# First raw-engine version of the whole fused layer: LayerNorm, selective-scan branch, gated FFN and residual, looped over the batch on five engines with hand-placed semaphores

A Trainium2 kernel in raw Bass, reviewed for correctness before it was run.

## The reference

~~~python
import numpy as np
import jax
import jax.numpy as jnp
def _softmax(x, axis=-1):
    return jax.nn.softmax(x, axis=axis)
def _gelu(x):
    return jax.nn.gelu(x, approximate=True)
def _silu(x):
    return jax.nn.silu(x)
def _sigmoid(x):
    return jax.nn.sigmoid(x)
def _layernorm(x, axis=-1, eps=1e-05):
    m = jnp.mean(x, axis=axis, keepdims=True)
    v = jnp.var(x, axis=axis, keepdims=True)
    return (x - m) / jnp.sqrt(v + eps)
def _scatter_add(tgt, idx, src, axis=0):
    return tgt.at[idx].add(src)
def _segment_sum(src, seg, n):
    return jax.ops.segment_sum(src, seg, n)
kernel_name = 'mk_recurrent_d1_jaxref_r8_84aeb4'
def setup_inputs(seed: int=0):
    np.random.seed(seed)
    _w = jnp.asarray
    def _L0_attn_setup():
        import jax, jax.numpy as jnp
        import numpy as np
        H = 512
        D = 1024
        N = 16
        K = 4
        R = 32
        BATCH = 1
        L = 256
        EPS = 1e-06
        def _rmsnorm(x, w):
            return x * jax.lax.rsqrt(jnp.mean(x * x, axis=-1, keepdims=True) + EPS) * w
        key = jax.random.key(seed)
        ks = jax.random.split(key, 10)
        s = 0.02
        return {'hidden_states': jax.random.normal(ks[0], (BATCH, L, H), jnp.float32), 'W_in': jax.random.normal(ks[1], (2 * D, H), jnp.float32) * s, 'conv_w': jax.random.normal(ks[2], (D, K), jnp.float32) * s, 'conv_b': jax.random.normal(ks[3], (D,), jnp.float32) * s, 'Wx': jax.random.normal(ks[4], (R + 2 * N, D), jnp.float32) * s, 'dt_ln_w': jnp.ones((R,), jnp.float32), 'b_ln_w': jnp.ones((N,), jnp.float32), 'c_ln_w': jnp.ones((N,), jnp.float32), 'Wdt': jax.random.normal(ks[5], (D, R), jnp.float32) * s, 'dt_bias': jax.random.normal(ks[6], (D,), jnp.float32) * s, 'A': -jnp.exp(jax.random.normal(ks[7], (D, N), jnp.float32) * 0.5), 'D_param': jnp.ones((D,), jnp.float32), 'W_out': jax.random.normal(ks[8], (H, D), jnp.float32) * s}
    _L0_attn_in = _L0_attn_setup()
    def _L0_ffn_setup():
        import jax, jax.numpy as jnp
        import numpy as np
        HIDDEN = 512
        INTER = 1376
        key = jax.random.key(seed)
        k0, k1, k2, k3 = jax.random.split(key, 4)
        scale_h = 1.0 / np.sqrt(HIDDEN)
        scale_i = 1.0 / np.sqrt(INTER)
        return {'x': jax.random.normal(k0, (4, 32, HIDDEN), dtype=jnp.float32), 'w_gate': jax.random.normal(k1, (INTER, HIDDEN), dtype=jnp.float32) * scale_h, 'w_up': jax.random.normal(k2, (INTER, HIDDEN), dtype=jnp.float32) * scale_h, 'w_down': jax.random.normal(k3, (HIDDEN, INTER), dtype=jnp.float32) * scale_i}
    _L0_ffn_in = _L0_ffn_setup()
    _d = {'L0_attn_hidden_states': _L0_attn_in['hidden_states'], 'L0_attn_W_in': _L0_attn_in['W_in'], 'L0_attn_conv_w': _L0_attn_in['conv_w'], 'L0_attn_conv_b': _L0_attn_in['conv_b'], 'L0_attn_Wx': _L0_attn_in['Wx'], 'L0_attn_dt_ln_w': _L0_attn_in['dt_ln_w'], 'L0_attn_b_ln_w': _L0_attn_in['b_ln_w'], 'L0_attn_c_ln_w': _L0_attn_in['c_ln_w'], 'L0_attn_Wdt': _L0_attn_in['Wdt'], 'L0_attn_dt_bias': _L0_attn_in['dt_bias'], 'L0_attn_A': _L0_attn_in['A'], 'L0_attn_D_param': _L0_attn_in['D_param'], 'L0_attn_W_out': _L0_attn_in['W_out'], 'L0_ffn_w_gate': _L0_ffn_in['w_gate'], 'L0_ffn_w_up': _L0_ffn_in['w_up'], 'L0_ffn_w_down': _L0_ffn_in['w_down']}
    _x0 = _d['L0_attn_hidden_states']
    _d['L0_attn_hidden_states'] = jax.random.normal(jax.random.fold_in(jax.random.key(seed), 1), (4, 512, 512), dtype=_x0.dtype)
    del _x0
    return _d
def reference(L0_attn_hidden_states, L0_attn_W_in, L0_attn_conv_w, L0_attn_conv_b, L0_attn_Wx, L0_attn_dt_ln_w, L0_attn_b_ln_w, L0_attn_c_ln_w, L0_attn_Wdt, L0_attn_dt_bias, L0_attn_A, L0_attn_D_param, L0_attn_W_out, L0_ffn_w_gate, L0_ffn_w_up, L0_ffn_w_down):
    def _L0_attn_ref(hidden_states, W_in, conv_w, conv_b, Wx, dt_ln_w, b_ln_w, c_ln_w, Wdt, dt_bias, A, D_param, W_out):
        import jax, jax.numpy as jnp
        import numpy as np
        H = 512
        D = 1024
        N = 16
        K = 4
        R = 32
        BATCH = 1
        L = 256
        EPS = 1e-06
        def _rmsnorm(x, w):
            return x * jax.lax.rsqrt(jnp.mean(x * x, axis=-1, keepdims=True) + EPS) * w
        proj = hidden_states @ W_in.T
        u, gate = jnp.split(proj, 2, axis=-1)
        x = jnp.transpose(u, (0, 2, 1))
        x = jax.lax.conv_general_dilated(x, conv_w[:, None, :], window_strides=(1,), padding=[(K - 1, 0)], dimension_numbers=('NCH', 'OIH', 'NCH'), feature_group_count=D)
        u = jax.nn.silu(jnp.transpose(x, (0, 2, 1)) + conv_b)
        ssm_p = u @ Wx.T
        dt, Bm, Cm = jnp.split(ssm_p, [R, R + N], axis=-1)
        dt = _rmsnorm(dt, dt_ln_w)
        Bm = _rmsnorm(Bm, b_ln_w)
        Cm = _rmsnorm(Cm, c_ln_w)
        delta = jax.nn.softplus(dt @ Wdt.T + dt_bias)
        def step(state, xs):
            d_t, B_t, C_t, u_t = xs
            dA = jnp.exp(d_t[..., None] * A)
            state = dA * state + (d_t * u_t)[..., None] * B_t[:, None, :]
            y_t = jnp.einsum('bdn,bn->bd', state, C_t)
            return (state, y_t)
        init = jnp.zeros((hidden_states.shape[0], D, N), hidden_states.dtype)
        xs = (jnp.swapaxes(delta, 0, 1), jnp.swapaxes(Bm, 0, 1), jnp.swapaxes(Cm, 0, 1), jnp.swapaxes(u, 0, 1))
        _, ys = jax.lax.scan(step, init, xs)
        y = jnp.swapaxes(ys, 0, 1) + u * D_param
        y = y * jax.nn.silu(gate)
        return y @ W_out.T
    def _L0_ffn_ref(x, w_gate, w_up, w_down):
        import jax, jax.numpy as jnp
        import numpy as np
        HIDDEN = 512
        INTER = 1376
        gate = jax.nn.silu(jnp.einsum('bsh,ih->bsi', x, w_gate))
        up = jnp.einsum('bsh,ih->bsi', x, w_up)
        return jnp.einsum('bsi,hi->bsh', gate * up, w_down)
    x = L0_attn_hidden_states
    xn = _layernorm(x, axis=-1)
    s = _L0_attn_ref(xn, L0_attn_W_in, L0_attn_conv_w, L0_attn_conv_b, L0_attn_Wx, L0_attn_dt_ln_w, L0_attn_b_ln_w, L0_attn_c_ln_w, L0_attn_Wdt, L0_attn_dt_bias, L0_attn_A, L0_attn_D_param, L0_attn_W_out)
    g = _silu(_L0_ffn_ref(xn, L0_ffn_w_gate, L0_ffn_w_up, L0_ffn_w_down))
    x = x + s * g
    return x
_drawn_inputs = setup_inputs
def setup_inputs(seed=0):
    import zlib
    import numpy as np
    out = dict(_drawn_inputs(seed))
    spreads = {'L0_attn_dt_ln_w': (1.0, 0.2),
     'L0_attn_b_ln_w': (1.0, 0.2),
     'L0_attn_c_ln_w': (1.0, 0.2),
     'L0_attn_D_param': (1.0, 0.2)}
    factors = {}
    for name, (base, spread) in spreads.items():
        noise = np.random.default_rng([zlib.crc32(name.encode()), seed]).standard_normal(out[name].shape)
        drawn = base * np.exp(spread * noise) if base else spread * noise
        out[name] = jnp.asarray(drawn.astype(out[name].dtype))
    for name, factor in factors.items():
        out[name] = (out[name] * factor).astype(out[name].dtype)
    return out
~~~

## The kernel

A first version; none has passed the check yet.

The kernel computes the whole layer in fp32 for one batch element per trip of a `Fori` loop that runs on every engine. Activations are held as [channel, time], so the convolution becomes shifted multiply-adds and the recurrence becomes `tensor_tensor_scan` over 32 (state, half) units, with a zero `dA` column restarting each channel row. Scan states are transposed on the PE so that C is a per-partition scalar, and the FFN matmuls are slotted between the units. `S` is shared by several phases to fit SBUF, and monotonic semaphores with batch-scaled targets order all engines.

~~~python
import numpy as np
import concourse.bass as bass
from concourse import mybir
from concourse.alu_op_type import AluOpType as ALU
from contextlib import ExitStack
NB, T, H, D, N, R, KC, I = 4, 512, 512, 1024, 16, 32, 4, 1376
P = 128
KH, KD, KI, TC = H // P, D // P, -(-I // P), T // P
HF = 2
JH = KD // HF
JQ = 2
QH = JH // JQ
UNITS = N * HF
F = R + 2 * N
LN_EPS, RMS_EPS = 1e-5, 1e-6
WD_RING, B_RING, S_RING = 3, 4, 3
def build(nc, x, w_in, w_out, w_x, w_dt, conv_w, conv_b, dt_b, a_par, d_par, ln_w, w_gu, w_dn, ident_d, out):
    fp32 = mybir.dt.float32
    ACT = mybir.ActivationFunctionType
    AX = mybir.AxisListType
    ctx = ExitStack()
    with ctx:
        def sb(name, shape):
            return ctx.enter_context(nc.sbuf_tensor("sb_" + name, shape, fp32))
        def sem(name):
            return ctx.enter_context(nc.semaphore(name))
        wout = sb("wout", [P, KD, H])
        wx = sb("wx", [P, KD, F])
        wdt = sb("wdt", [R, D])
        cw = sb("cw", [P, KD, KC])
        cb = sb("cb", [P, KD])
        dtb = sb("dtb", [P, KD])
        apar = sb("apar", [P, KD, N])
        dpar = sb("dpar", [P, KD])
        lnw = sb("lnw", [P, F])
        ident = sb("ident", [P, P])
        half = sb("half", [P, 3 * TC])
        win = sb("win", [P, KH, D])
        wgu = sb("wgu", [P, 2, 2, KH, P])
        wdn = sb("wdn", [P, WD_RING, H])
        xnT = sb("xnT", [P, KH, T])
        u = sb("u", [P, KD, T])
        delta = sb("delta", [P, KD, T])
        v = sb("v", [P, KD, T])
        nrm = sb("nrm", [P, TC, F])
        dtB = sb("dtB", [R + N, T])
        bb = sb("bb", [P, B_RING, T])
        dA = sb("dA", [P, S_RING, JQ, T])
        dBu = sb("dBu", [P, S_RING, JQ, T])
        h = sb("h", [P, 2, JH, T])
        yT = sb("yT", [P, TC, D])
        gffn = sb("gffn", [P, TC, H])
        S = sb("S", [P, KI, T])
        stats = sb("stats", [P, TC, 6])
        mv = sb("mv", [P, 3, TC])
        rstd = sb("rstd", [P, 2, TC])
        ms = sb("ms", [P, 3, TC, 3])
        xt = S[:, 0:TC, :]
        acc_r = [S[:, 4 + r, :] for r in range(2)]
        tmp_r = [S[:, 6 + r, :] for r in range(2)]
        ssm = S[:, 10, 0:TC * F].rearrange("p (c f) -> p c f", f=F)
        sg_r = [S[:, r, :] for r in range(2)]
        xres = S[:, 4:4 + TC, :]
        o_r = [S[:, 8 + r, :] for r in range(2)]
        pj = [ctx.enter_context(nc.psum_tensor(f"pj{i}", [P, T], fp32)) for i in range(4)]
        hT = [ctx.enter_context(nc.psum_tensor(f"hT{i}", [P, T], fp32)) for i in range(TC)]
        b_dram = nc.dram_tensor("b_rows", [N, T], fp32, kind="Internal").ap()
        const_in = sem("const_in")
        init_done = sem("init_done")
        x_in = sem("x_in")
        win_in = sem("win_in")
        ln_stat = sem("ln_stat")
        ln_aggr = sem("ln_aggr")
        ln_var = sem("ln_var")
        ln_rstd = sem("ln_rstd")
        xn_done = sem("xn_done")
        xT_ps = sem("xT_ps")
        xT_done = sem("xT_done")
        u_ps = sem("u_ps")
        tap0_done = sem("tap0_done")
        tap_done = sem("tap_done")
        ue_done = sem("ue_done")
        ur_done = sem("ur_done")
        u_done = sem("u_done")
        ssm_ps = sem("ssm_ps")
        sq_done = sem("sq_done")
        ms_done = sem("ms_done")
        mse_done = sem("mse_done")
        rms_done = sem("rms_done")
        nm_done = sem("nm_done")
        nrm_done = sem("nrm_done")
        dtT_ps = sem("dtT_ps")
        dtT_done = sem("dtT_done")
        b_out = sem("b_out")
        b_in = [sem(f"b_in{r}") for r in range(B_RING)]
        z_ps = sem("z_ps")
        sp_done = sem("sp_done")
        lin_done = sem("lin_done")
        del_done = sem("del_done")
        v_done = sem("v_done")
        dA_done = sem("dA_done")
        dBu_done = sem("dBu_done")
        scan_done = sem("scan_done")
        hT_ps = sem("hT_ps")
        y_done = sem("y_done")
        wgu_in = [sem(f"wgu_in{r}") for r in range(2)]
        wdn_in = [sem(f"wdn_in{r}") for r in range(WD_RING)]
        fg_ps = sem("fg_ps")
        fu_ps = sem("fu_ps")
        fe_done = sem("fe_done")
        fr_done = sem("fr_done")
        fs_done = sem("fs_done")
        f_done = sem("f_done")
        dn_used = sem("dn_used")
        ge_done = sem("ge_done")
        gr_done = sem("gr_done")
        g_done = sem("g_done")
        gt_ps = sem("gt_ps")
        yb_ps = sem("yb_ps")
        gte_done = sem("gte_done")
        gtr_done = sem("gtr_done")
        sg_done = sem("sg_done")
        yu_done = sem("yu_done")
        yg_done = sem("yg_done")
        o_ps = sem("o_ps")
        og_done = sem("og_done")
        o_done = sem("o_done")
        xr_in = sem("xr_in")
        out_dma = [sem(f"out_dma{r}") for r in range(2)]
        consts = [(wout, w_out), (wx, w_x), (wdt, w_dt), (cw, conv_w), (cb, conv_b), (dtb, dt_b),
                  (apar, a_par), (dpar, d_par), (ident, ident_d)]
        N_CONST = 16 * (len(consts) + 1)
        def ffn_slots(i):
            first_down = 2 * KI
            if i < first_down:
                return i // 2, i % 2, []
            share = [first_down + (t * (UNITS - first_down)) // KI for t in range(KI)]
            return None, None, [t for t in range(KI) if share[t] == i]
        block = ctx.enter_context(nc.Block())
        @block.sync
        def _(sp):
            for dst, src in consts:
                sp.dma_start(dst[:], src).then_inc(const_in, 16)
            sp.dma_start(lnw[:, :], ln_w.partition_broadcast(P)).then_inc(const_in, 16)
            with sp.Fori(0, NB) as b:
                sp.wait_ge(yg_done, b * KD)
                sp.wait_ge(sg_done, b * KD)
                sp.dma_start(xt, x[bass.ds(b, 1), :, :].rearrange("o (c p) h -> p (o c) h", p=P)).then_inc(x_in, 16)
                sp.dma_start(win[:, :, :], w_in[0]).then_inc(win_in, 16)
                sp.wait_ge(dn_used, b * KI)
                for t in range(2):
                    sp.dma_start(wgu[:, t % 2], w_gu[t]).then_inc(wgu_in[t % 2], 16)
                for t in range(WD_RING):
                    sp.dma_start(wdn[:, t, :], w_dn[t]).then_inc(wdn_in[t], 16)
                sp.wait_ge(dtT_done, b + 1)
                sp.dma_start(b_dram, dtB[R:R + N, :]).then_inc(b_out, 16)
                sp.wait_ge(b_out, (b + 1) * 16)
                for n in range(B_RING):
                    sp.dma_start(bb[:, n, :], b_dram[n, :].partition_broadcast(P)).then_inc(b_in[n], 16)
                sp.wait_ge(u_ps, (b + 1) * KD)
                sp.dma_start(win[:, :, :], w_in[1]).then_inc(win_in, 16)
                for n in range(N):
                    if n + B_RING < N:
                        sp.wait_ge(dBu_done, b * UNITS * QH + (n + 1) * HF * QH)
                        m = n + B_RING
                        sp.dma_start(bb[:, m % B_RING, :], b_dram[m, :].partition_broadcast(P)).then_inc(b_in[m % B_RING], 16)
                    if n + 2 < KI:
                        sp.wait_ge(fu_ps, b * KI + n + 1)
                        sp.dma_start(wgu[:, n % 2], w_gu[n + 2]).then_inc(wgu_in[n % 2], 16)
                for t in range(WD_RING, KI):
                    sp.wait_ge(dn_used, b * KI + t - WD_RING + 1)
                    sp.dma_start(wdn[:, t % WD_RING, :], w_dn[t]).then_inc(wdn_in[t % WD_RING], 16)
                sp.wait_ge(dn_used, (b + 1) * KI)
                sp.dma_start(xres, x[bass.ds(b, 1), :, :].rearrange("o (c p) h -> p (o c) h", p=P)).then_inc(xr_in, 16)
                for c in range(TC):
                    sp.wait_ge(o_done, b * TC + c + 1)
                    sp.dma_start(out[bass.ds(b, 1), c * P:(c + 1) * P, :].rearrange("o p h -> p (o h)"), o_r[c % 2]).then_inc(out_dma[c % 2], 16)
            for r in range(2):
                sp.wait_ge(out_dma[r], NB * TC * 8)
        @block.scalar
        def _(act):
            nc.scalar.preload_act_table_set("natural_log_exp_and_others")
            act.wait_ge(const_in, N_CONST)
            act.wait_ge(init_done, 3)
            with act.Fori(0, NB) as b:
                for k in range(KH):
                    act.wait_ge(xT_ps, b * KH + k + 1)
                    nc.scalar.copy(xnT[:, k, :], pj[k][:, :]).then_inc(xT_done, 1)
                for j in range(KD + 1):
                    if j < KD:
                        act.wait_ge(u_ps, b * KD + j + 1)
                        if j >= 2:
                            act.wait_ge(u_done, b * KD + j - 1)
                        nc.scalar.activation(acc_r[j % 2], pj[j % 4][:, :], ACT.Identity, bias=cb[:, j:j + 1],
                                             scale=cw[:, j, KC - 1:KC]).then_inc(tap0_done, 1)
                    if j > 0:
                        i = j - 1
                        act.wait_ge(tap_done, (b * KD + i + 1) * (KC - 1))
                        nc.scalar.activation(tmp_r[i % 2], acc_r[i % 2], ACT.Exp, scale=-1.0).then_inc(ue_done, 1)
                        act.wait_ge(ue_done, b * 2 * KD + 2 * i + 1)
                        nc.scalar.activation(tmp_r[i % 2], tmp_r[i % 2], ACT.Identity, bias=1.0).then_inc(ue_done, 1)
                act.wait_ge(ssm_ps, b + 1)
                p_ssm = pj[0][:, 0:TC * F].rearrange("p (c f) -> p c f", f=F)
                nc.scalar.activation(nrm[:, :, :], p_ssm, ACT.Square).then_inc(sq_done, 1)
                nc.scalar.copy(ssm[:, :, :], p_ssm).then_inc(sq_done, 1)
                act.wait_ge(dtT_ps, b + 1)
                nc.scalar.copy(dtB[:, :], pj[1][0:R + N, :]).then_inc(dtT_done, 1)
                for j in range(KD):
                    act.wait_ge(z_ps, b * KD + j + 1)
                    if j >= 2:
                        act.wait_ge(del_done, b * KD + j - 1)
                    a = acc_r[j % 2]
                    k = b * 3 * KD + 3 * j
                    nc.scalar.activation(a, pj[j % 4][:, :], ACT.Abs, bias=dtb[:, j:j + 1]).then_inc(sp_done, 1)
                    act.wait_ge(sp_done, k + 1)
                    nc.scalar.activation(a, a, ACT.Exp, scale=-1.0).then_inc(sp_done, 1)
                    act.wait_ge(sp_done, k + 2)
                    nc.scalar.activation(a, a, ACT.Ln, bias=1.0).then_inc(sp_done, 1)
                def silu_den(dst, src, done, count):
                    nc.scalar.activation(dst, src, ACT.Exp, scale=-1.0).then_inc(done, 1)
                    act.wait_ge(done, count + 1)
                    nc.scalar.activation(dst, dst, ACT.Identity, bias=1.0).then_inc(done, 1)
                for i in range(UNITS):
                    n, hf = i // HF, i % HF
                    for q in range(QH):
                        s = i * QH + q
                        if i == 0:
                            act.wait_ge(del_done, b * KD + (q + 1) * JQ)
                        elif i == 1:
                            act.wait_ge(del_done, b * KD + JH + (q + 1) * JQ)
                        if s >= S_RING:
                            act.wait_ge(scan_done, b * UNITS * QH + s - S_RING + 1)
                        for e in range(JQ):
                            j = hf * JH + q * JQ + e
                            last = nc.scalar.activation(dA[:, s % S_RING, e, 1:T], delta[:, j, 1:T], ACT.Exp,
                                                        scale=apar[:, j, n:n + 1])
                        last.then_inc(dA_done, 1)
                    if i >= 2 and i % 2 == 0 and (i - 2) // 2 < KI:
                        t = (i - 2) // 2
                        act.wait_ge(fg_ps, b * KI + t + 1)
                        if t >= TC:
                            act.wait_ge(fs_done, b * KI + t - TC + 1)
                        silu_den(gffn[:, t % TC, :], pj[2 * t % 4][:, :], fe_done, b * 2 * KI + 2 * t)
                act.wait_ge(dn_used, (b + 1) * KI)
                for c in range(TC):
                    if c == 0:
                        act.wait_ge(fs_done, (b + 1) * KI)
                    silu_den(gffn[:, c, :], pj[c][:, :], ge_done, b * 2 * TC + 2 * c)
                for j in range(KD):
                    act.wait_ge(gt_ps, b * KD + j + 1)
                    if j >= 2:
                        act.wait_ge(yg_done, b * KD + j - 1)
                    silu_den(sg_r[j % 2], pj[j % 2][:, :], gte_done, b * 2 * KD + 2 * j)
        @block.gpsimd
        def _(pool):
            pool.wait_ge(init_done, 3)
            with pool.Fori(0, NB) as b:
                pool.wait_ge(ln_var, b + 1)
                nc.gpsimd.tensor_tensor(rstd[:, 1, :], rstd[:, 0, :], half[:, 0:TC], ALU.pow).then_inc(ln_rstd, 1)
                for j in range(KD):
                    pool.wait_ge(ur_done, b * KD + j + 1)
                    nc.gpsimd.tensor_tensor(u[:, j, :], acc_r[j % 2], tmp_r[j % 2], ALU.mult).then_inc(u_done, 1)
                pool.wait_ge(mse_done, (b + 1) * 2)
                nc.gpsimd.tensor_tensor(ms[:, 2].rearrange("p c g -> p (c g)"), ms[:, 1].rearrange("p c g -> p (c g)"),
                                        half[:, :], ALU.pow).then_inc(rms_done, 1)
                for j in range(KD):
                    pool.wait_ge(sp_done, b * 3 * KD + 3 * (j + 1))
                    pool.wait_ge(lin_done, b * KD + j + 1)
                    nc.gpsimd.tensor_tensor(delta[:, j, :], acc_r[j % 2], tmp_r[j % 2], ALU.add).then_inc(del_done, 1)
                    pool.wait_ge(del_done, b * KD + j + 1)
                    nc.gpsimd.tensor_tensor(v[:, j, :], delta[:, j, :], u[:, j, :], ALU.mult).then_inc(v_done, 1)
                pool.wait_ge(v_done, (b + 1) * KD)
                for i in range(UNITS):
                    n, hf = i // HF, i % HF
                    if hf == 0:
                        pool.wait_ge(b_in[n % B_RING], b * (N // B_RING) * 16 + (n // B_RING + 1) * 16)
                    for q in range(QH):
                        s = i * QH + q
                        j = hf * JH + q * JQ
                        if s >= S_RING:
                            pool.wait_ge(scan_done, b * UNITS * QH + s - S_RING + 1)
                        nc.gpsimd.tensor_tensor(dBu[:, s % S_RING, :, :], v[:, j:j + JQ, :],
                                                bb[:, n % B_RING, :].unsqueeze(1).to_broadcast([P, JQ, T]),
                                                ALU.mult).then_inc(dBu_done, 1)
                for j in range(KD):
                    pool.wait_ge(sg_done, b * KD + j + 1)
                    pool.wait_ge(yu_done, b * KD + j + 1)
                    nc.gpsimd.tensor_tensor(u[:, j, :], u[:, j, :], sg_r[j % 2], ALU.mult).then_inc(yg_done, 1)
                pool.wait_ge(xr_in, (b + 1) * 16)
                for c in range(TC):
                    pool.wait_ge(og_done, b * TC + c + 1)
                    nc.gpsimd.tensor_tensor(o_r[c % 2], o_r[c % 2], xres[:, c, :], ALU.add).then_inc(o_done, 1)
        @block.vector
        def _(dve):
            nc.vector.memset(half[:, :], -0.5).then_inc(init_done, 1)
            for e in range(JQ):
                nc.vector.memset(dA[:, :, e, 0:1], 0.0).then_inc(init_done, 1)
            dve.wait_ge(const_in, N_CONST)
            with dve.Fori(0, NB) as b:
                dve.wait_ge(x_in, (b + 1) * 16)
                for c in range(TC):
                    nc.vector.bn_stats(stats[:, c, :], xt[:, c, :]).then_inc(ln_stat, 1)
                dve.wait_ge(ln_stat, (b + 1) * TC)
                nc.vector.tensor_tensor(mv[:, 0, :], stats[:, :, 1], stats[:, :, 4], ALU.add).then_inc(ln_aggr, 1)
                nc.vector.tensor_tensor(mv[:, 1, :], stats[:, :, 1], stats[:, :, 4], ALU.subtract).then_inc(ln_aggr, 1)
                nc.vector.tensor_tensor(mv[:, 2, :], stats[:, :, 2], stats[:, :, 5], ALU.add).then_inc(ln_aggr, 1)
                dve.wait_ge(ln_aggr, b * 6 + 3)
                nc.vector.tensor_scalar(mv[:, 0, :], mv[:, 0, :], 0.5, None, ALU.mult).then_inc(ln_aggr, 1)
                nc.vector.tensor_tensor(mv[:, 1, :], mv[:, 1, :], mv[:, 1, :], ALU.mult).then_inc(ln_aggr, 1)
                nc.vector.tensor_scalar(mv[:, 2, :], mv[:, 2, :], 1.0 / H, LN_EPS, ALU.mult, ALU.add).then_inc(ln_aggr, 1)
                dve.wait_ge(ln_aggr, b * 6 + 6)
                nc.vector.scalar_tensor_tensor(out=rstd[:, 0, :], in0=mv[:, 1, :], scalar=0.25, in1=mv[:, 2, :],
                                               op0=ALU.mult, op1=ALU.add).then_inc(ln_var, 1)
                dve.wait_ge(ln_rstd, b + 1)
                for c in range(TC):
                    nc.vector.tensor_scalar(xt[:, c, :], xt[:, c, :], mv[:, 0, c:c + 1], rstd[:, 1, c:c + 1],
                                            ALU.subtract, ALU.mult).then_inc(xn_done, 1)
                for j in range(KD):
                    dve.wait_ge(u_ps, b * KD + j + 1)
                    for k in range(1, KC):
                        if k == 1:
                            dve.wait_ge(tap0_done, b * KD + j + 1)
                        else:
                            dve.wait_ge(tap_done, (b * KD + j) * (KC - 1) + k - 1)
                        nc.vector.scalar_tensor_tensor(
                            out=acc_r[j % 2][:, k:T], in0=pj[j % 4][:, 0:T - k], scalar=cw[:, j, KC - 1 - k:KC - k],
                            in1=acc_r[j % 2][:, k:T], op0=ALU.mult, op1=ALU.add).then_inc(tap_done, 1)
                    dve.wait_ge(ue_done, b * 2 * KD + 2 * (j + 1))
                    nc.vector.reciprocal(tmp_r[j % 2], tmp_r[j % 2]).then_inc(ur_done, 1)
                dve.wait_ge(sq_done, (b + 1) * 2)
                nc.vector.tensor_reduce(ms[:, 0, :, 0:1], nrm[:, :, 0:R], AX.X, ALU.add).then_inc(ms_done, 1)
                nc.vector.tensor_reduce(ms[:, 0, :, 1:3], nrm[:, :, R:F].rearrange("p c (g n) -> p c g n", n=N),
                                        AX.X, ALU.add).then_inc(ms_done, 1)
                dve.wait_ge(ms_done, (b + 1) * 2)
                nc.vector.tensor_scalar(ms[:, 1, :, 0:1], ms[:, 0, :, 0:1], 1.0 / R, RMS_EPS, ALU.mult, ALU.add).then_inc(mse_done, 1)
                nc.vector.tensor_scalar(ms[:, 1, :, 1:3], ms[:, 0, :, 1:3], 1.0 / N, RMS_EPS, ALU.mult, ALU.add).then_inc(mse_done, 1)
                dve.wait_ge(rms_done, b + 1)
                nc.vector.tensor_tensor(nrm[:, :, 0:R], ssm[:, :, 0:R], ms[:, 2, :, 0:1].to_broadcast([P, TC, R]),
                                        ALU.mult).then_inc(nm_done, 1)
                nc.vector.tensor_tensor(nrm[:, :, R:F].rearrange("p c (g n) -> p c g n", n=N),
                                        ssm[:, :, R:F].rearrange("p c (g n) -> p c g n", n=N),
                                        ms[:, 2, :, 1:3].unsqueeze(3).to_broadcast([P, TC, 2, N]),
                                        ALU.mult).then_inc(nm_done, 1)
                dve.wait_ge(nm_done, (b + 1) * 2)
                nc.vector.tensor_tensor(nrm[:, :, :], nrm[:, :, :], lnw[:, :].unsqueeze(1).to_broadcast([P, TC, F]),
                                        ALU.mult).then_inc(nrm_done, 1)
                for j in range(KD):
                    dve.wait_ge(z_ps, b * KD + j + 1)
                    dve.wait_ge(sp_done, b * 3 * KD + 3 * j + 1)
                    if j >= 2:
                        dve.wait_ge(del_done, b * KD + j - 1)
                    nc.vector.tensor_scalar(tmp_r[j % 2], pj[j % 4][:, :], dtb[:, j:j + 1], 0.0,
                                            ALU.add, ALU.max).then_inc(lin_done, 1)
                def add_state(i, c):
                    n, hf = i // HF, i % HF
                    y = yT[:, c, hf * JH * P:(hf + 1) * JH * P]
                    cn = nrm[:, c, R + N + n:R + N + n + 1]
                    dve.wait_ge(hT_ps, b * UNITS * TC + i * TC + c + 1)
                    if n == 0:
                        nc.vector.tensor_scalar(y, hT[c][:, :], cn, None, ALU.mult).then_inc(y_done, 1)
                    else:
                        dve.wait_ge(y_done, b * UNITS * TC + (i - HF) * TC + c + 1)
                        nc.vector.scalar_tensor_tensor(out=y, in0=hT[c][:, :], scalar=cn, in1=y,
                                                       op0=ALU.mult, op1=ALU.add).then_inc(y_done, 1)
                def ffn_tile(t):
                    g, up = pj[2 * t % 4], pj[(2 * t + 1) % 4]
                    dve.wait_ge(fe_done, b * 2 * KI + 2 * (t + 1))
                    nc.vector.reciprocal(gffn[:, t % TC, :], gffn[:, t % TC, :]).then_inc(fr_done, 1)
                    if t in (8, 9):
                        dve.wait_ge(out_dma[t % 2], b * TC * 8)
                    dve.wait_ge(fr_done, b * KI + t + 1)
                    nc.vector.tensor_tensor(S[:, t, :], g[:, :], gffn[:, t % TC, :], ALU.mult).then_inc(fs_done, 1)
                    dve.wait_ge(fu_ps, b * KI + t + 1)
                    dve.wait_ge(fs_done, b * KI + t + 1)
                    nc.vector.tensor_tensor(S[:, t, :], S[:, t, :], up[:, :], ALU.mult).then_inc(f_done, 1)
                for i in range(UNITS):
                    for q in range(QH):
                        s = i * QH + q
                        dve.wait_ge(dA_done, b * UNITS * QH + s + 1)
                        dve.wait_ge(dBu_done, b * UNITS * QH + s + 1)
                        if i >= 2 and q == 0:
                            dve.wait_ge(hT_ps, b * UNITS * TC + (i - 1) * TC)
                        nc.vector.tensor_tensor_scan(
                            h[:, i % 2, q * JQ:(q + 1) * JQ, :].rearrange("p j t -> p (j t)"),
                            dA[:, s % S_RING].rearrange("p j t -> p (j t)"),
                            dBu[:, s % S_RING].rearrange("p j t -> p (j t)"),
                            0.0, ALU.mult, ALU.add).then_inc(scan_done, 1)
                        if i > 0:
                            for c in range(q * TC // QH, (q + 1) * TC // QH):
                                add_state(i - 1, c)
                    if i >= 2 and i % 2 == 0 and (i - 2) // 2 < KI:
                        ffn_tile((i - 2) // 2)
                for c in range(TC):
                    add_state(UNITS - 1, c)
                for c in range(TC):
                    dve.wait_ge(ge_done, b * 2 * TC + 2 * (c + 1))
                    nc.vector.reciprocal(gffn[:, c, :], gffn[:, c, :]).then_inc(gr_done, 1)
                    dve.wait_ge(gr_done, b * TC + c + 1)
                    nc.vector.tensor_tensor(gffn[:, c, :], pj[c][:, :], gffn[:, c, :], ALU.mult).then_inc(g_done, 1)
                for j in range(KD):
                    dve.wait_ge(yb_ps, b * KD + j + 1)
                    nc.vector.scalar_tensor_tensor(out=u[:, j, :], in0=u[:, j, :], scalar=dpar[:, j:j + 1],
                                                   in1=pj[2 + j % 2][:, :], op0=ALU.mult, op1=ALU.add).then_inc(yu_done, 1)
                    dve.wait_ge(gte_done, b * 2 * KD + 2 * (j + 1))
                    nc.vector.reciprocal(sg_r[j % 2], sg_r[j % 2]).then_inc(gtr_done, 1)
                    dve.wait_ge(gtr_done, b * KD + j + 1)
                    nc.vector.tensor_tensor(sg_r[j % 2], pj[j % 2][:, :], sg_r[j % 2], ALU.mult).then_inc(sg_done, 1)
                for c in range(TC):
                    dve.wait_ge(o_ps, b * TC + c + 1)
                    if c >= 2:
                        dve.wait_ge(out_dma[c % 2], b * TC * 8 + c // 2 * 16)
                    nc.vector.tensor_tensor(o_r[c % 2], pj[c][:, :], gffn[:, c, :], ALU.mult).then_inc(og_done, 1)
        @block.tensor
        def _(pe):
            pe.wait_ge(const_in, N_CONST)
            with pe.Fori(0, NB) as b:
                pe.wait_ge(og_done, b * TC)
                for k in range(KH):
                    for c in range(TC):
                        if k == 0:
                            pe.wait_ge(xn_done, b * TC + c + 1)
                        last = nc.tensor.transpose(pj[k][:, c * P:(c + 1) * P], xt[:, c, k * P:(k + 1) * P], ident[:, :])
                    last.then_inc(xT_ps, 1)
                pe.wait_ge(xT_done, (b + 1) * KH)
                pe.wait_ge(win_in, b * 32 + 16)
                for j in range(KD):
                    if j >= 4:
                        pe.wait_ge(tap_done, (b * KD + j - 3) * (KC - 1))
                    for k in range(KH):
                        last = nc.tensor.matmul(pj[j % 4][:, :], win[:, k, j * P:(j + 1) * P], xnT[:, k, :],
                                                start=(k == 0), stop=(k == KH - 1))
                    last.then_inc(u_ps, 1)
                pe.wait_ge(u_done, (b + 1) * KD)
                for c in range(TC):
                    for j in range(KD):
                        last = nc.tensor.matmul(pj[0][:, c * F:(c + 1) * F], u[:, j, c * P:(c + 1) * P], wx[:, j, :],
                                                start=(j == 0), stop=(j == KD - 1))
                last.then_inc(ssm_ps, 1)
                pe.wait_ge(nrm_done, b + 1)
                for c in range(TC):
                    last = nc.tensor.matmul(pj[1][0:F, c * P:(c + 1) * P], nrm[:, c, :], ident[:, :], start=True, stop=True)
                last.then_inc(dtT_ps, 1)
                pe.wait_ge(dtT_done, b + 1)
                for j in range(KD):
                    if j >= 4:
                        pe.wait_ge(lin_done, b * KD + j - 3)
                    nc.tensor.matmul(pj[j % 4][:, :], wdt[:, j * P:(j + 1) * P], dtB[0:R, :],
                                     start=True, stop=True).then_inc(z_ps, 1)
                def ffn_part(t, part):
                    if part == 0:
                        pe.wait_ge(wgu_in[t % 2], b * 16 * ((KI + 1 - t % 2) // 2) + 16 * (t // 2 + 1))
                        if t < 2:
                            pe.wait_ge(lin_done, b * KD + 6 + 2 * t)
                        else:
                            pe.wait_ge(f_done, b * KI + t - 1)
                    for k in range(KH):
                        last = nc.tensor.matmul(pj[(2 * t + part) % 4][:, :], wgu[:, t % 2, part, k, :], xnT[:, k, :],
                                                start=(k == 0), stop=(k == KH - 1))
                    last.then_inc(fu_ps if part else fg_ps, 1)
                def ffn_down(t):
                    slot, turns = t % WD_RING, (KI + WD_RING - 1 - t % WD_RING) // WD_RING
                    pe.wait_ge(wdn_in[slot], b * 16 * turns + 16 * (t // WD_RING + 1))
                    pe.wait_ge(f_done, b * KI + (KI if t == 0 else t + 1))
                    for c in range(TC):
                        last = nc.tensor.matmul(pj[c][:, :], S[:, t, c * P:(c + 1) * P], wdn[:, slot, :],
                                                start=(t == 0), stop=(t == KI - 1))
                    last.then_inc(dn_used, 1)
                for i in range(UNITS):
                    pe.wait_ge(scan_done, b * UNITS * QH + (i + 1) * QH)
                    for c in range(TC):
                        if i > 0:
                            pe.wait_ge(y_done, b * UNITS * TC + (i - 1) * TC + c + 1)
                        for j in range(JH):
                            last = nc.tensor.transpose(hT[c][:, j * P:(j + 1) * P], h[:, i % 2, j, c * P:(c + 1) * P],
                                                       ident[:, :])
                        last.then_inc(hT_ps, 1)
                    t, part, downs = ffn_slots(i)
                    if t is not None:
                        ffn_part(t, part)
                    for t in downs:
                        ffn_down(t)
                pe.wait_ge(win_in, (b + 1) * 32)
                pe.wait_ge(y_done, (b + 1) * UNITS * TC)
                pe.wait_ge(g_done, (b + 1) * TC)
                for j in range(KD):
                    if j >= 2:
                        pe.wait_ge(sg_done, b * KD + j - 1)
                    for k in range(KH):
                        last = nc.tensor.matmul(pj[j % 2][:, :], win[:, k, j * P:(j + 1) * P], xnT[:, k, :],
                                                start=(k == 0), stop=(k == KH - 1))
                    last.then_inc(gt_ps, 1)
                    for c in range(TC):
                        last = nc.tensor.transpose(pj[2 + j % 2][:, c * P:(c + 1) * P], yT[:, c, j * P:(j + 1) * P],
                                                   ident[:, :])
                    last.then_inc(yb_ps, 1)
                pe.wait_ge(yg_done, (b + 1) * KD)
                for c in range(TC):
                    for j in range(KD):
                        last = nc.tensor.matmul(pj[c][:, :], u[:, j, c * P:(c + 1) * P], wout[:, j, :],
                                                start=(j == 0), stop=(j == KD - 1))
                    last.then_inc(o_ps, 1)
def kernel(**inputs):
    import concourse.bacc as bacc
    from concourse.bass_utils import run_bass_kernel_spmd
    def get(name):
        return np.asarray(inputs[name])
    def tiles(w):
        return np.ascontiguousarray(w.reshape(-1, P, w.shape[1]).transpose(1, 0, 2))
    def pad(w):
        return np.concatenate([w, np.zeros((KI * P - I, w.shape[1]), w.dtype)])
    w_in = get("L0_attn_W_in").T
    gate_up = [pad(get(f"L0_ffn_{n}")).T.reshape(KH, P, KI, P) for n in ("w_gate", "w_up")]
    arrays = {
        "x": get("L0_attn_hidden_states"),
        "w_in": np.stack([tiles(w_in[:, :D]), tiles(w_in[:, D:])]),
        "w_out": tiles(get("L0_attn_W_out").T),
        "w_x": tiles(get("L0_attn_Wx").T),
        "w_dt": get("L0_attn_Wdt").T,
        "conv_w": tiles(get("L0_attn_conv_w")),
        "conv_b": get("L0_attn_conv_b").reshape(KD, P).T,
        "dt_b": get("L0_attn_dt_bias").reshape(KD, P).T,
        "a_par": tiles(get("L0_attn_A")),
        "d_par": get("L0_attn_D_param").reshape(KD, P).T,
        "ln_w": np.concatenate([get("L0_attn_dt_ln_w"), get("L0_attn_b_ln_w"), get("L0_attn_c_ln_w")]),
        "w_gu": np.stack(gate_up).transpose(3, 2, 0, 1, 4),
        "w_dn": pad(get("L0_ffn_w_down").T).reshape(KI, P, H),
        "ident": np.eye(P, dtype=np.float32),
    }
    nc = bacc.Bacc("TRN2", target_bir_lowering=False, num_devices=1)
    args = []
    for name in arrays:
        arrays[name] = np.ascontiguousarray(arrays[name])
        args.append(nc.dram_tensor(name, arrays[name].shape, mybir.dt.float32, kind="ExternalInput").ap())
    out = nc.dram_tensor("out", (NB, T, H), mybir.dt.float32, kind="ExternalOutput").ap()
    build(nc, *args, out)
    r = run_bass_kernel_spmd(nc, [arrays], core_ids=[0])
    return r.results[0]["out"]
~~~

## The check

The check is the build for the chip, then a run in the instruction-level simulator with its race detector on. The run must end, and the outputs must be finite and agree with the reference within bounds. The ways it can end:

A. it passes
B. a data race: two accesses to the same memory (SBUF, PSUM or DRAM) that nothing orders, a PSUM bank conflict among them
C. a semaphore race: a wait that different increments can meet, or an increment or clear that is not ordered with a wait and can change what the wait sees
D. deadlock or hang: instructions wait on each other for ever, whether the build finds the cycle, the simulator stops, or the run times out
E. NaN or inf turns up in an output or on the way
F. wrong values: finite, but they differ from the reference by more than the check allows
G. a read of memory that was never written or still holds another tile's data, or an access out of bounds
H. the build refuses the kernel: no space, an operand or instruction that the hardware rules do not allow, or a check of the builder such as low-precision accumulation
I. the chip stops the program with an error

## The review, before the run

**Space.** The large tensors come to 209,920 B per partition and the small ones to 1,872 B, so 211,792 B in all. The Trainium skill's SBUF page gives about 208 KiB usable (212,992 B). It fits with about 1,200 B left. `pj` and `hT` take exactly eight PSUM banks. There are 69 semaphores.

**Reuse of `S`.**
- `xt` reloads slots 0-3 after `sp.wait_ge(yg_done, b * KD)`. The previous trip's full `dn_used` wait covers slots 2-3.
- `xres` overwrites slots 4-7 only after `dn_used` reaches (b+1)*11.
- Next-trip `acc_r`/`tmp_r` writes follow the Pool's `xres` reads. SP waits for every `o_done` before the next x load, and `x_in` leads through DVE and PE to `u_ps`.
- Slots 8-9 are guarded by `if t in (8, 9)` at b*32, matching two output DMAs of 16 per ring slot per trip. For c >= 2 the target is b*32+16, so only one DMA per semaphore is in flight.

**DMA counts.**
- `wgu_in` gets 6 and 5 loads per trip, and `(KI + 1 - t % 2) // 2` gives 6 and 5.
- `wdn_in` gets 4, 4 and 3 loads, and `turns` agrees.
- `b_in` gets 4 loads per slot, matching `N // B_RING`.
- `win_in` targets b*32+16 and (b+1)*32. The second load is issued only after `u_ps`.
- `b_dram` is written and then awaited through `b_out` before it is read. Old reads finish before `yg_done`.

**PSUM.**
- u tiles: PE waits for all three taps of tile j-4. Tap 1 waits `tap0_done`, so ACT and DVE never share a bank.
- z tiles: `lin_done` implies Abs is finished, because DVE waits `sp_done` at 3j+1.
- FFN tile t uses the banks of tile t-2 and waits `f_done` b*11+t-1.
- Down projection: t=0 waits all 11 `f_done`. Its four groups sit in separate banks, and the interleaved transposes use the `hT` banks.
- The ssm groups share `pj[0]` but run one after another on disjoint columns.
- `pj[2 + j % 2]` is rewritten after `sg_done` rather than `yu_done`. This holds because the DVE finishes yu first and then waits `gtr_done` before the sg multiply.

**Scan rings.** `dA` and `dBu` at step s wait `scan_done` s-2 for a ring of three. `h[i % 2]` waits `hT_ps` (i-1)*4, so unit i-2 has been transposed. `hT[c]` waits the previous unit's `y_done`. In-place y waits for unit i-2.

**Deadlock.** PE stops at unit 22 for `f_done` 11. DVE's tile 10 closes its own unit 22 and needs only PE unit 21 and ACT unit 22. SP reaches the fourth `wdn` load after `dBu_done` 48, which is unit 23. PE needs that load at unit 24. The conv ring (ACT one tile behind) and the gate ring also unwind.

**Same-engine hazards.** The LN statistics, tap chain, softplus chain, silu denominators, `nrm` product and `v` all wait on their own semaphore first.

**Uninitialised reads.** ACT writes only columns 1:T of `dA`, and both memsets cover column 0 of all three slots. FFN padding is zero. Only 48 of the 64 written rows of `pj[1]` are copied.

**Values.** The even/odd variance merge is right: sum of M2 / 512 + 0.25·diff². Tap order, softplus as max(z,0)+ln(1+exp(-|z|)), the C offset R+N+n, the gate half of `W_in` and the residual on raw x all match the reference. No exponential comes near overflow.

**Least trust.** Builder acceptance cannot be settled from the code alone. The doubtful forms are:
- Pool `ALU.pow` with tensor operands.
- `tensor_reduce` writing a [P,4,1] output beside a [P,4,2] one.
- `rearrange("o p h -> p (o h)")` merging a size-1 dimension.
- Up to hundreds of register-valued wait targets per engine.
- The margin of about 1,200 B.

Chances: A 0.57, B 0.10, C 0.04, D 0.04, E 0.01, F 0.04, G 0.03, H 0.16, I 0.01.

Forecast: A.

## The result

The version passed the check.

## Why

The build accepted every form and the simulated run agreed with the reference. No earlier try and no run with a part left out is shown. The slips below are therefore worked out from the code and are not run.

**Output ring.** `o_r` is `S` slots 8 and 9, which later hold FFN tiles 8 and 9. Inside a trip, `dve.wait_ge(out_dma[c % 2], b * TC * 8 + c // 2 * 16)` keeps one store in flight per slot. The second store of each slot meets no wait in its own trip. In the next trip, `if t in (8, 9): dve.wait_ge(out_dma[t % 2], b * TC * 8)` holds the write, and 32 is exactly two stores of 16. It makes the DVE know that both stores are complete before tile data overwrites their rows.

**PSUM handover to the down projection.** FFN tile 10 uses `pj[0]` and `pj[1]`. PE issues down tile 0 at unit 22, and DVE multiplies tile 10 at the end of its own unit 22. The target `(KI if t == 0 else t + 1)` makes PE wait for all eleven tiles. A plain `t + 1` would let `start=True` overwrite gate and up values not yet read.

**No cycle there.** DVE's tile 10 needs `fu_ps` from PE unit 21 and the transposes of unit 21. Both stand earlier in PE's code than the `f_done` wait. For weights, SP loads `wdn` tile 3 after `dBu_done` 48, that is after unit 23. PE first needs that load at unit 24.

**Scan rings.** At step s, the writers of `dA` and `dBu` wait for `scan_done` s - 2, so step s - 3 has left the slot. `h[:, i % 2]` waits until unit i - 2 is transposed. A target one lower would let a writer reach a slot still being scanned.

**State restart.** ACT writes only `dA[:, s % S_RING, e, 1:T]`. The memset zeros in column 0 survive every trip and cut the flattened scan between channel rows. Writing from column 0 would leak state into the next row.

**Reuse across trips.**
- `u`: DVE waits for every `o_ps` before its next trip, and Pool's new writes follow DVE's `ur_done`.
- `yT`: DVE has waited for every `yb_ps` before it rewrites the buffer.
- `gffn` and the `pj` banks: PE opens each trip with `pe.wait_ge(og_done, b * TC)`.
- `xnT`: ACT rewrites it only after `xT_ps`, which PE raises behind its gate matmuls, and ACT has already waited for every `gt_ps`.

**DMA counts.** Per trip, `b_in` gets 4 loads per slot, `wgu_in` gets 6 and 5, and `wdn_in` gets 4, 4 and 3. The targets use the same numbers. Each ring slot has its own semaphore, and a reload waits for the consumer of the previous load, so two loads never fill one count together. `const_in` is shared by ten loads but is only awaited at its full 160.

**Numerics.** Softplus is max(z, 0) + ln(1 + exp(-|z|)), so that exponential never exceeds 1. The variance merges the two `bn_stats` halves correctly. Three DVE semaphore steps separate the dependent parts.

**Not settled.** A pass does not show the margin to the value bounds. Some orderings rest on an engine finishing its own instructions in order. One is the rewrite of `pj[2 + j % 2]` behind `sg_done` rather than `yu_done`. The race detector raised nothing there, but the pass does not show which ordering it relied on.

## On a chip

It also leaves open whether the in-order completion that some PSUM rewrites rely on holds under real timing. The PSUM page says that an overlap in one bank and quadrant raises an error instead of stalling.

## The review in hindsight

The forecast was right. The steps that decided it were the counts. One was the 211,792 B total against about 208 KiB. Another was the per-slot DMA counts against `turns` and `(KI + 1 - t % 2) // 2`. The third was the placement of PE and DVE around unit 22, which closed the most likely deadlock. Noting that the `out_dma` guard at b*32 covers both stores of a slot closed the least obvious reuse.

There are two real gaps. "The conv ring (ACT one tile behind) and the gate ring also unwind" is stated without numbers. The conv case needs one step: when ACT reaches tile j it waits for `u_done` of tile j - 2, whose exponential ACT issued one loop step earlier. The review also never lists the reuse of `u`, `yT`, `xnT`, `delta` and `v` from trip to trip, although that reuse is a main risk in a `Fori` kernel. Lines such as `dve.wait_ge(o_ps, b * TC + c + 1)` and `dve.wait_ge(yb_ps, b * KD + j + 1)` close two of these.

Putting the largest single share of the remaining doubt (0.16 of 0.43) on builder acceptance was reasonable, because no line of the code could settle it.

## What to carry to other kernels

In a loop with hand-placed, ever-growing semaphores, write down the increments per trip for each semaphore and ring slot and compare them with the factor on `b` in every wait. For a buffer shared by several phases, look for the last reader of the previous trip, output stores included, and name the wait that holds the next writer. Give each in-flight DMA slot its own semaphore, since the Trainium skill's DMA page shows that two transfers sharing one can satisfy a wait early.
